# A change to a kernel

A Trainium2 kernel in raw Bass. Each change is traced through the code before it is run; then its result is given, and at the end why.

## The inputs

From the reference program:

~~~python
kernel_name = 'mk_adj_resnorm_d2_adj_r2_05a495'
~~~

The reference program's inputs, by name, type and shape:

~~~text
x: float32 [64, 128, 128]
adj: float32 [128, 128]
L0_gnn_Wg0: float32 [128, 128]
L0_gnn_bg0: float32 [128]
L0_gnn_Wg1: float32 [128, 128]
L0_gnn_bg1: float32 [128]
L0_gnn_Wih: float32 [4, 512, 128]
L0_gnn_Whh: float32 [4, 512, 128]
L0_gnn_bih: float32 [4, 512]
L0_gnn_bhh: float32 [4, 512]
L1_gnn_W1: float32 [256, 128]
L1_gnn_b1: float32 [256]
L1_gnn_g1: float32 [256]
L1_gnn_be1: float32 [256]
L1_gnn_W2: float32 [128, 256]
L1_gnn_b2: float32 [128]
L1_gnn_g2: float32 [128]
L1_gnn_be2: float32 [128]
~~~

## The kernel

This version passes the check below. Parts that the changes do not touch are left out, as marked.

~~~python
import concourse.bass as bass
from concourse import mybir
from concourse.alu_op_type import AluOpType as ALU
from contextlib import ExitStack
F32 = mybir.dt.float32
F32R = mybir.dt.float32r
ACT = mybir.ActivationFunctionType
AX = mybir.AxisListType
B, T, D = 64, 128, 128
HID = 256
HALVES = HID // D
GATES = 4
I, F, G, O = range(GATES)
SKIPS = 4
NB = 4
COLS = NB * T
SLOTS = 2
CHUNKS = B // NB
EPS = 1e-5
FUNCS = {I: ACT.Sigmoid, F: ACT.Sigmoid, G: ACT.Tanh, O: ACT.Sigmoid}
ROW_BIH, ROW_BHH = 0, SKIPS * GATES
ROW_BG0 = 2 * SKIPS * GATES
# ... lines 23 to 28 left out
NROWS = ROW_BE2 + 1
def lstm_plan(p):
    windows = T // p
    per_chunk = 8 if windows % 16 == 0 else 7
    return per_chunk, windows // (per_chunk * SLOTS)
def gates_of(step):
    return [I, G, O] if step == 0 else [I, G, F, O]
def need(engine, counter, value):
    if not (isinstance(value, int) and value <= 0):
        engine.wait_ge(counter, value)
def at_chunk(j, stage):
    c = j - stage
    return None if isinstance(c, int) and not 0 <= c < CHUNKS else c
def pipelined(engine, lag, unroll, iteration):
    first = -(-(lag + SLOTS) // unroll) * unroll
    for j in range(first):
        iteration(j, j % unroll)
    with engine.Fori(first, CHUNKS - unroll + 1, unroll) as j:
        for n in range(unroll):
            iteration(j + n, n)
    for j in range(CHUNKS, CHUNKS + lag):
        iteration(j, j % unroll)
def build(nc, x, adj, Wg0, bg0, Wg1, bg1, Wih, Whh, bih, bhh, W1, b1, g1, be1, W2, b2, g2, be2, out):
# ... lines 52 to 54 left out
    with kept:
        def sb(name, shape, dt=F32, where=kept):
            return where.enter_context(nc.sbuf_tensor(name, shape, dt))
        def sem(name):
            return kept.enter_context(nc.semaphore(name))
        H_hi = sb("H_hi", [128, T, B], F32R)
        H_lo = sb("H_lo", [128, T, B], F32R)
        ident = sb("ident", [128, 128])
# ... lines 63 to 67 left out
        bank = [kept.enter_context(nc.psum_tensor(f"bank{n}", [128, COLS], F32)) for n in range(8)]
# ... lines 69 to 78 left out
def first_gnn(nc, sb, sem, mem, bank, x_v, adj, Wg0, bg0, Wg1, bg1, Wih, Whh, bih, bhh, W1, b1, g1, be1,
# ... lines 80 to 82 left out
    NG = len(P1_GATES)
    def tile(name, shape, dt=F32):
        return sb(name, shape, dt, mem)
# ... lines 86 to 96 left out
    ones = tile("ones", [128, 128])
    agg_bias = tile("agg_bias", [128, 1, T])
    rows = tile("rows", [NROWS, D])
    w1_nat = tile("w1_nat", [128, HALVES, D])
    w2_nat = tile("w2_nat", [128, HALVES, D])
    GROUPS = [(0, 0)] + [(p, k) for p in range(1, SKIPS) for k in range(2)]
# ... lines 103 to 119 left out
    ones_made = sem("ones_made")
# ... lines 121 to 128 left out
    agg_made, agg_out = sem("agg_made"), sem("agg_out")
# ... lines 130 to 136 left out
    P_ADJ, P_ROWS, P_W, P_HAT, P_LSTM = 1, 2, 3, 4, 5
    LATE = {CHUNKS + k: (1 + 2 * k, 2 + 2 * k) for k in range(len(GROUPS) // 2)}
    def group_bank(n):
        return agg_bank if n and n % 2 == 0 else spare
    def by_gate(ap):
        return ap.rearrange("p (g d) -> p g d", g=GATES)
    with nc.Block() as block:
        @block.sync
        def _(sp):
            sp.dma_start(adj_sb[:, :], adj).then_inc(adj_in, 16)
            for k in range(SLOTS):
                sp.dma_start(xs[k][:, :, :], x_v[:, k * NB:(k + 1) * NB, :]).then_inc(x_in[k], 16)
            sp.dma_start(wg0[:, :], Wg0).then_inc(wg_in, 16)
            sp.dma_start(wg1[:, :], Wg1).then_inc(wg_in, 16)
            sp.dma_start(bg1_row[:, :], bg1.rearrange("(o d) -> o d", o=1)).then_inc(wg_in, 16)
            sp.dma_start(w1_nat[:, :, :], W1.rearrange("(n h) d -> h n d", n=HALVES)).then_inc(small_in, 16)
            sp.dma_start(w2_nat[:, :, :], W2.rearrange("o (n h) -> o n h", n=HALVES)).then_inc(small_in, 16)
            with sp.Fori(SLOTS, CHUNKS - SLOTS + 1, SLOTS) as c:
                for k in range(SLOTS):
                    sp.wait_ge(agg_made, c + (k - SLOTS + 1))
                    sp.dma_start(xs[k][:, :, :], x_v[:, bass.ds((c + k) * NB, NB), :]).then_inc(x_in[k], 16)
        @block.gpsimd
        def _(pool):
            nc.gpsimd.memset(ident[:, :], 0.0).then_inc(ident_zero, 1)
            nc.gpsimd.memset(ones[:, :], 1.0).then_inc(ones_made, 1)
            pool.wait_ge(ident_zero, 1)
            nc.gpsimd.affine_select(out=ident[:, :], in_=ident[:, :], compare_op=ALU.not_equal, fill=1.0, base=0,
                                    pattern=[[-1, 128]], channel_multiplier=1).then_inc(ident_made, 1)
        @block.tensor
        def _(pe):
            def weight_group(n):
                pe.wait_ge(w_in[n], 16)
                need(pe, prep_lo, n - 1)
                for g in range(GATES):
                    last = nc.tensor.transpose(group_bank(n)[:, g * D:(g + 1) * D], w_nat[n][:, g, :], ident[:, :])
                last.then_inc(prep_made, 1)
# ... lines 173 to 238 left out
        def _(act):
            for n, (p, k) in enumerate(GROUPS):
                if n == 1:
                    act.dma_start(rows[ROW_BIH:ROW_BHH, :], bih.rearrange("p (g h) -> (p g) h", g=GATES)).then_inc(rows_in, 16)
                    act.dma_start(rows[ROW_BHH:ROW_BG0, :], bhh.rearrange("p (g h) -> (p g) h", g=GATES)).then_inc(rows_in, 16)
                    for row, v, size in ((ROW_BG0, bg0, 1), (ROW_B1, b1, HALVES), (ROW_G1, g1, HALVES), (ROW_BE1, be1, HALVES),
                                         (ROW_B2, b2, 1), (ROW_G2, g2, 1), (ROW_BE2, be2, 1)):
                        act.dma_start(rows[row:row + size, :], v.rearrange("(n h) -> n h", n=size)).then_inc(rows_in, 16)
                act.dma_start(w_nat[n][:, :, :], (Wih, Whh)[k][p].rearrange("(g h) d -> h g d", g=GATES)).then_inc(w_in[n], 16)
            def weight_group(n):
                p, k = GROUPS[n]
                act.wait_ge(prep_made, P_LSTM + n)
                nc.scalar.copy(w_hi[p][k][:, :, :], by_gate(group_bank(n)[:, :])).then_inc(prep_hi, 1)
            def early(j):
                if j == 0:
                    act.wait_ge(dve_prep, 5)
                    nc.scalar.activation(degs[:, 6:7], degs[:, 4:5], ACT.Sqrt).then_inc(root_out, 1)
                if j == 1:
                    act.wait_ge(prep_made, P_W)
                    nc.scalar.copy(w1T[:, :, :], bank[2][:, 0:2 * D].rearrange("p (n d) -> p n d", n=HALVES))
                    nc.scalar.copy(w2T[:, :, :], bank[2][:, 2 * D:4 * D].rearrange("p (n d) -> p n d", n=HALVES)).then_inc(act_prep, 1)
                if j == 2:
                    weight_group(0)
            act.wait_ge(prep_made, P_ADJ)
            nc.scalar.copy(adjT[:, :], bank[0][:, 0:T]).then_inc(act_prep, 1)
            nc.scalar.copy(bg1_all[:, 0, :], bank[0][:, 128:256])
            nc.scalar.copy(a_normT[:, :], bank[0][:, 256:384]).then_inc(act_prep, 1)
            def iteration(j, n):
                lstm = at_chunk(j, CELL)
                if lstm is not None:
                    need(act, state_made, lstm)
                    for k, g in enumerate(P1_GATES):
                        act.wait_ge(gates_made, lstm * NG + (k + 1))
                        nc.scalar.activation(gate[g][:, :], gate_bank[g][:, :], FUNCS[g],
                                             bias=gate_bias[:, g:g + 1]).then_inc(gates_out, 1)
                c, k = at_chunk(j, H2), (n - H2) % SLOTS
                if c is not None:
                    act.wait_ge(h2_made, c + 1)
                    nc.scalar.activation(h2_hi[k][:, :], h2_bank[:, :], ACT.Relu).then_inc(h2_hi_out, 1)
                if lstm is not None:
                    act.wait_ge(cell_made, lstm + 1)
                    nc.scalar.activation(cell_tanh[:, :], cell[:, :], ACT.Tanh).then_inc(tanh_out, 1)
                c = at_chunk(j, H1)
                if c is not None:
                    act.wait_ge(pre1_out, c + 1)
                    nc.scalar.activation(h1[:, :, :], pre1[:, :, :], ACT.Relu).then_inc(h1_out, 1)
                c = at_chunk(j, AGG)
                if c is not None:
                    act.wait_ge(agg_made, c + 1)
                    nc.scalar.copy(agg[:, :], agg_bank[:, :]).then_inc(agg_out, 1)
                if isinstance(j, int):
                    early(j)
                    for n in LATE.get(j, ()):
                        weight_group(n)
            pipelined(act, CELL, SLOTS, iteration)
# ... lines 294 to 296 left out
            def step(ins):
                done[0] += 1
                ins.then_inc(dve_prep, 1)
                dve.wait_ge(dve_prep, done[0])
            def weight_group(n):
                p, k = GROUPS[n]
                dve.wait_ge(prep_hi, n + 1)
                nc.vector.tensor_tensor(w_lo[p][k][:, :, :], by_gate(group_bank(n)[:, :]), w_hi[p][k][:, :, :].bitcast(F32),
                                        ALU.subtract).then_inc(prep_lo, 1)
# ... lines 306 to 368 left out
def lstms(nc, sb, sem, mem, bank, H_hi, H_lo, gate_bias, w_hi, w_lo):
# ... lines 370 to 384 left out
    START = 2
# ... lines 386 to 392 left out
    def positions(buf, i, p, per_chunk, x, step):
        first = i * (SLOTS * per_chunk) + x * per_chunk
        grouped = buf[:, 0:T // p * p, :].rearrange("d (w s) b -> d w s b", s=p)
        return grouped[:, bass.ds(first, per_chunk), step, :]
    def earlier(i, p):
        covered, read = (SLOTS * lstm_plan(q)[0] * q for q in (p - 1, p))
        return i * (read // covered) + -(-read // covered)
    with nc.Block() as block:
        @block.gpsimd
        def _(pool):
            for counters in (gates_made, gates_out, cell_made, tanh_out, state_out, forgot, split):
                for x in range(SLOTS):
                    pool.sem_inc(counters[x], START)
        @block.tensor
        def _(pe):
            for p, per_chunk, iters, at, per in plan:
                n = per_chunk * B
                with pe.Fori(0, iters) as i:
                    if p > 2:
                        _, _, _, at0, per0 = plan[p - 3]
                        for y in range(SLOTS):
                            pe.wait_ge(state_out[y], earlier(i, p) * per0["steps"] + at0["steps"])
                    gate_no = 0
                    for step in range(p):
                        gates = gates_of(step)
                        for x in range(SLOTS):
                            pe.wait_ge(gates_out[x], i * per["gates"] + (at["gates"] + gate_no))
                            in_hi = positions(H_hi, i, p, per_chunk, x, step)
                            in_lo = positions(H_lo, i, p, per_chunk, x, step)
                            for g in gates:
                                ps = bank[x * GATES + g][:, 0:n]
                                nc.tensor.matmul(ps, w_hi[p - 1][0][:, g, :], in_hi, start=True, stop=False)
                                nc.tensor.matmul(ps, w_hi[p - 1][0][:, g, :], in_lo, start=False, stop=False)
                                last = nc.tensor.matmul(ps, w_lo[p - 1][0][:, g, :], in_hi, start=False, stop=step == 0)
                                if step == 0:
                                    last.then_inc(gates_made[x], 1)
                        if step > 0:
                            for x in range(SLOTS):
                                pe.wait_ge(state_out[x], i * per["steps"] + (at["steps"] + step))
                                for g in gates:
                                    ps = bank[x * GATES + g][:, 0:n]
                                    nc.tensor.matmul(ps, w_hi[p - 1][1][:, g, :], state_hi[x][:, 0:n], start=False, stop=False)
                                    nc.tensor.matmul(ps, w_hi[p - 1][1][:, g, :], state_lo[x][:, 0:n], start=False, stop=False)
                                    nc.tensor.matmul(ps, w_lo[p - 1][1][:, g, :], state_hi[x][:, 0:n],
                                                     start=False, stop=True).then_inc(gates_made[x], 1)
                        gate_no += len(gates)
        @block.scalar
        def _(act):
            for p, per_chunk, iters, at, per in plan:
                n = per_chunk * B
                def gate_functions(i, x, step, gate_no, which):
                    for k in which:
                        g, j = gates_of(step)[k], (p - 1) * GATES + gates_of(step)[k]
                        act.wait_ge(gates_made[x], i * per["gates"] + (at["gates"] + gate_no + k + 1))
                        nc.scalar.activation(act_sb[x][g][:, 0:n], bank[x * GATES + g][:, 0:n], FUNCS[g],
                                             bias=gate_bias[:, j:j + 1]).then_inc(gates_out[x], 1)
                def tanh_of_cell(i, x, step):
                    act.wait_ge(cell_made[x], i * per["steps"] + (at["steps"] + step + 1))
                    nc.scalar.activation(cell_tanh[x][:, 0:n], cell[x][:, 0:n], ACT.Tanh).then_inc(tanh_out[x], 1)
                with act.Fori(0, iters) as i:
                    gate_no = 0
                    for step in range(p):
                        count = len(gates_of(step))
                        for x in range(SLOTS):
                            if step == 0:
                                act.wait_ge(split[x], i * (2 * per["steps"]) + (2 * (at["steps"] - START) + START - 1))
                            gate_functions(i, x, step, gate_no, range(2))
                            if x > 0:
                                tanh_of_cell(i, x - 1, step)
                            gate_functions(i, x, step, gate_no, range(2, count))
                        tanh_of_cell(i, SLOTS - 1, step)
                        gate_no += count
        @block.vector
        def _(dve):
            base_forgot = START
            for p, per_chunk, iters, at, per in plan:
                n = per_chunk * B
                per_forgot = 2 * (p - 1)
                def cell_input(i, x, step, gate_no):
                    gate = act_sb[x]
                    dve.wait_ge(gates_out[x], i * per["gates"] + (at["gates"] + gate_no + 2))
                    target, counter = (cell[x], cell_made[x]) if step == 0 else (cell_in[x], forgot[x])
                    nc.vector.tensor_tensor(target[:, 0:n], gate[I][:, 0:n], gate[G][:, 0:n], ALU.mult).then_inc(counter, 1)
                def cell_update(i, x, step, gate_no):
                    gate = act_sb[x]
                    dve.wait_ge(gates_out[x], i * per["gates"] + (at["gates"] + gate_no + 3))
                    nc.vector.tensor_tensor(cell[x][:, 0:n], gate[F][:, 0:n], cell[x][:, 0:n], ALU.mult).then_inc(forgot[x], 1)
                    dve.wait_ge(forgot[x], i * per_forgot + (base_forgot + 2 * step))
                    nc.vector.tensor_tensor(cell[x][:, 0:n], cell[x][:, 0:n], cell_in[x][:, 0:n], ALU.add).then_inc(cell_made[x], 1)
                def new_state(i, x, step, gate_no):
                    dve.wait_ge(gates_out[x], i * per["gates"] + (at["gates"] + gate_no + len(gates_of(step))))
                    dve.wait_ge(tanh_out[x], i * per["steps"] + (at["steps"] + step + 1))
                    nc.vector.tensor_tensor(state[x][:, 0:n], act_sb[x][O][:, 0:n], cell_tanh[x][:, 0:n],
                                            ALU.mult).then_inc(split[x], 1)
                def split_state(i, x, step):
                    if step == p - 1:
                        to_hi = positions(H_hi, i, p, per_chunk, x, step)
                        to_lo = positions(H_lo, i, p, per_chunk, x, step)
                        st = state[x][:, 0:n].rearrange("p (w b) -> p w b", b=B)
                    else:
                        to_hi, to_lo, st = state_hi[x][:, 0:n], state_lo[x][:, 0:n], state[x][:, 0:n]
                    done = i * (2 * per["steps"]) + 2 * (at["steps"] - START + step) + START
                    dve.wait_ge(split[x], done + 1)
                    nc.vector.tensor_copy(to_hi, st).then_inc(split[x], 1)
                    dve.wait_ge(split[x], done + 2)
                    nc.vector.tensor_tensor(to_lo, st, to_hi.bitcast(F32), ALU.subtract).then_inc(state_out[x], 1)
                with dve.Fori(0, iters) as i:
                    gate_no = 0
                    for step in range(p):
                        for x in range(SLOTS):
                            cell_input(i, x, step, gate_no)
                            if x > 0:
                                new_state(i, x - 1, step, gate_no)
                            if step > 0:
                                cell_update(i, x, step, gate_no)
                            if x > 0:
                                split_state(i, x - 1, step)
                        new_state(i, SLOTS - 1, step, gate_no)
                        split_state(i, SLOTS - 1, step)
                        gate_no += len(gates_of(step))
                base_forgot += iters * per_forgot
def second_gnn(nc, sb, sem, mem, bank, x_v, out_v, H_hi, H_lo, ident, a_hatT, w1T, w2T, cols):
    x1 = sb("x1", [128, B, D])
    hid = [sb(f"hid{n}", [128, B * T]) for n in range(HALVES)]
    o_all = hid[0]
    RING = 4
    xr = [sb(f"xr{k}", [128, NB, D]) for k in range(SLOTS)]
    h_sum = [sb(f"h_sum{k}", [128, NB, T]) for k in range(SLOTS)]
    res = [sb(f"res{k}", [128, NB, D]) for k in range(SLOTS)]
    normed = [sb(f"normed{k}", [128, NB, D]) for k in range(RING)]
    hh = [sb(f"hh{k}", [128, HALVES, COLS]) for k in range(SLOTS)]
    agg = [hh[k][:, 0, :] for k in range(SLOTS)]
    y = h_sum
    st = [sb(f"st{k}", [128, NB, 6]) for k in range(SLOTS)]
    sums = [sb(f"sums{k}", [128, NB, 2]) for k in range(SLOTS)]
    diff, sqdiff, mean, var_sum, root, rstd, shift_row = (
        [sb(f"{n}{k}", [128, NB, 1]) for k in range(SLOTS)]
        for n in ("diff", "sqdiff", "mean", "var_sum", "root", "rstd", "shift_row"))
    eps = sb("eps", [128, 1])
    warm = sb("warm", [128, 1])
    bst = [sb(f"bst{n}", [128, CHUNKS, 6]) for n in range(3)]
    bmv = sb("bmv", [128, 3, 2])
    broot, brs, scale, mshift, shift = (sb(n, [128, 3, 1]) for n in ("broot", "brs", "scale", "mshift", "shift"))
    xr_in = [sem(f"xr_in{k}") for k in range(SLOTS)]
    stored = [sem(f"stored{k}") for k in range(RING)]
    eps_made, bn_root, bn_step, bn1_done, bn2_done = (sem(n) for n in ("eps_made", "bn_root", "bn_step", "bn1_done", "bn2_done"))
    hsum_out, hT_made, res_out = (sem(n) for n in ("hsum_out", "hT_made", "res_out"))
    x1_kept = [sem(f"x1_kept{k}") for k in range(SLOTS)]
    st_out, sums_out, sqdiff_out, var_out, root_out, rstd_out, shift_out, part_a, part_b = (
        sem(n) for n in ("st_out", "sums_out", "sqdiff_out", "var_out", "ln_root_out", "rstd_out", "shift_out", "part_a", "part_b"))
    agg_made, agg_out, hid_made, hid_out, bst_out = (sem(n) for n in ("agg2_made", "agg2_out", "hid_made", "hid_out", "bst_out"))
    hh_out, o_made, o_out, ost_out = (sem(n) for n in ("hh_out", "o_made", "o_out", "ost_out"))
    y_out, yT_made, res2_out = (sem(n) for n in ("y_out", "yT_made", "res2_out"))
    TURN, LN, LN_END, AGG, HIDDEN, STATS = range(6)
    def ln_start(dve, c, past, k):
        for b in range(NB):
            last = nc.vector.bn_stats(st[k][:, b, :], res[k][:, b, :])
        last.then_inc(st_out, 1)
        dve.wait_ge(st_out, c + (past + 1))
        nc.vector.tensor_tensor(sums[k][:, :, :], st[k][:, :, 1:3], st[k][:, :, 4:6], ALU.add)
        nc.vector.tensor_tensor(diff[k][:, :, 0], st[k][:, :, 1], st[k][:, :, 4], ALU.subtract).then_inc(sums_out, 1)
        dve.wait_ge(sums_out, c + (past + 1))
        nc.vector.tensor_scalar(mean[k][:, :, 0], sums[k][:, :, 0], 0.5, None, ALU.mult)
        nc.vector.scalar_tensor_tensor(out=sqdiff[k][:, :, 0], in0=diff[k][:, :, 0], scalar=D / 4, in1=diff[k][:, :, 0],
                                       op0=ALU.mult, op1=ALU.mult).then_inc(sqdiff_out, 1)
        dve.wait_ge(sqdiff_out, c + (past + 1))
        nc.vector.tensor_tensor(var_sum[k][:, :, 0], sqdiff[k][:, :, 0], sums[k][:, :, 1], ALU.add).then_inc(var_out, 1)
    def ln_root(act, c, past, k):
        act.wait_ge(var_out, c + (past + 1))
        nc.scalar.activation(root[k][:, :, 0], var_sum[k][:, :, 0], ACT.Sqrt, bias=eps[:, 0:1], scale=1.0 / D).then_inc(root_out, 1)
    def ln_scale(dve, c, past, k):
        dve.wait_ge(root_out, c + (past + 1))
        nc.vector.reciprocal(rstd[k][:, :, 0], root[k][:, :, 0]).then_inc(rstd_out, 1)
        dve.wait_ge(rstd_out, c + (past + 1))
        nc.vector.scalar_tensor_tensor(out=shift_row[k][:, :, 0], in0=mean[k][:, :, 0], scalar=-1.0, in1=rstd[k][:, :, 0],
                                       op0=ALU.mult, op1=ALU.mult).then_inc(shift_out, 1)
    def ln_by_act(act, c, past, k, target, batches):
        act.wait_ge(shift_out, c + (past + 1))
        for b in batches:
            last = nc.scalar.activation(target[:, b, :], res[k][:, b, :], ACT.Identity, bias=shift_row[k][:, b, :],
                                        scale=rstd[k][:, b, :])
        last.then_inc(part_a, 1)
    def ln_by_dve(k, target, batches):
        for b in batches:
            last = nc.vector.tensor_scalar(target[:, b, :], res[k][:, b, :], mean[k][:, b, 0:1], rstd[k][:, b, 0:1],
                                           ALU.subtract, ALU.mult)
        last.then_inc(part_b, 1)
    ACT1, DVE1 = range(0, 3), range(3, NB)
    ACT3, DVE3 = range(0, 3), range(3, NB)
    def batch_norm(dve, count, which, gain, bias, done):
        lo, hi = which[0], which[-1] + 1
        for n in which:
            last = nc.vector.bn_aggr(bmv[:, n, :], bst[n][:, :, :].rearrange("p c s -> p (c s)"))
        last.then_inc(bn_step, 1)
        dve.wait_ge(bn_root, count // 4 + 1)
        nc.vector.reciprocal(brs[:, lo:hi, 0], broot[:, lo:hi, 0]).then_inc(bn_step, 1)
        dve.wait_ge(bn_step, count + 2)
        nc.vector.tensor_tensor(scale[:, lo:hi, 0], brs[:, lo:hi, 0], gain, ALU.mult).then_inc(bn_step, 1)
        dve.wait_ge(bn_step, count + 3)
        nc.vector.tensor_tensor(mshift[:, lo:hi, 0], bmv[:, lo:hi, 0], scale[:, lo:hi, 0], ALU.mult).then_inc(bn_step, 1)
        dve.wait_ge(bn_step, count + 4)
        nc.vector.tensor_tensor(shift[:, lo:hi, 0], bias, mshift[:, lo:hi, 0], ALU.subtract).then_inc(done, 1)
    def columns(c):
        return bass.ds(c * COLS, COLS)
    def batches_of(c):
        return bass.ds(c * NB, NB)
    with nc.Block() as block:
        @block.sync
        def _(sp):
            def keep(c, k):
                sp.wait_ge(part_a, c + 1)
                sp.wait_ge(part_b, c + 1)
                sp.dma_start(x1[:, batches_of(c), :], normed[k][:, :, :]).then_inc(x1_kept[k], 16)
            for k in range(SLOTS):
                sp.dma_start(xr[k][:, :, :], x_v[:, k * NB:(k + 1) * NB, :]).then_inc(xr_in[k], 16)
            with sp.Fori(SLOTS, CHUNKS - SLOTS + 1, SLOTS) as c:
                for k in range(SLOTS):
                    sp.wait_ge(res_out, c + (k - SLOTS + 1))
                    sp.dma_start(xr[k][:, :, :], x_v[:, batches_of(c + k), :]).then_inc(xr_in[k], 16)
                    keep(c + (k - SLOTS), k)
            for c in range(CHUNKS - SLOTS, CHUNKS):
                keep(c, c % SLOTS)
            with sp.Fori(0, CHUNKS - RING + 1, RING) as c:
                for k in range(RING):
                    sp.wait_ge(part_a, c + (CHUNKS + k + 1))
                    sp.wait_ge(part_b, c + (CHUNKS + k + 1))
                    sp.dma_start(out_v[:, batches_of(c + k), :], normed[k][:, :, :]).then_inc(stored[k], 16)
            for k in range(RING):
                sp.wait_ge(stored[k], 16 * (CHUNKS // RING) + 16)
        @block.gpsimd
        def _(pool):
            for k in range(RING):
                pool.sem_inc(stored[k], 16)
            nc.gpsimd.memset(eps[:, :], EPS).then_inc(eps_made, 1)
            def sum_parts(c, n):
                k = n % SLOTS
                need(pool, hT_made, c + (1 - SLOTS))
                nc.gpsimd.tensor_tensor(h_sum[k][:, :, :].rearrange("p b t -> p t b"), H_hi[:, :, batches_of(c)].bitcast(F32),
                                        H_lo[:, :, batches_of(c)].bitcast(F32), ALU.add).then_inc(hsum_out, 1)
            pipelined(pool, 0, SLOTS, sum_parts)
        @block.tensor
        def _(pe):
            def first_pass(j, n):
                c, k = at_chunk(j, AGG), (n - AGG) % SLOTS
                if c is not None:
                    pe.wait_ge(part_a, c + 1)
                    pe.wait_ge(part_b, c + 1)
                    need(pe, agg_out, c + (1 - SLOTS))
                    for b in range(NB):
                        last = nc.tensor.matmul(bank[2 + k][:, b * T:(b + 1) * T], normed[k][:, b, :], a_hatT[:, :], start=True, stop=True)
                    last.then_inc(agg_made, 1)
                c, k = at_chunk(j, HIDDEN), (n - HIDDEN) % SLOTS
                if c is not None:
                    pe.wait_ge(agg_out, c + 1)
                    need(pe, hid_out, c + (1 - SLOTS))
                    for h in range(HALVES):
                        last = nc.tensor.matmul(bank[4 + 2 * k + h][:, :], w1T[:, h, :], agg[k], start=True, stop=True)
                    last.then_inc(hid_made, 1)
                c, k = at_chunk(j, TURN), (n - TURN) % SLOTS
                if c is not None:
                    pe.wait_ge(hsum_out, c + 1)
                    need(pe, res_out, c + (1 - SLOTS))
                    for b in range(NB):
                        last = nc.tensor.transpose(bank[k][:, b * D:(b + 1) * D], h_sum[k][:, b, :], ident[:, :])
                    last.then_inc(hT_made, 1)
            def second_pass(c, n):
                k = n % SLOTS
                pe.wait_ge(hh_out, c + 1)
                need(pe, o_out, c + (1 - SLOTS))
                for h in range(HALVES):
                    last = nc.tensor.matmul(bank[k][:, :], w2T[:, h, :], hh[k][:, h, :], start=h == 0, stop=h == HALVES - 1)
                last.then_inc(o_made, 1)
            def third_pass(c, n):
                k = n % SLOTS
                pe.wait_ge(y_out, c + 1)
                need(pe, res2_out, c + (1 - SLOTS))
                for b in range(NB):
                    last = nc.tensor.transpose(bank[2 + k][:, b * D:(b + 1) * D], y[k][:, b, :], ident[:, :])
                last.then_inc(yT_made, 1)
            pipelined(pe, HIDDEN, SLOTS, first_pass)
            pipelined(pe, 0, SLOTS, second_pass)
            pipelined(pe, 0, SLOTS, third_pass)
        @block.scalar
        def _(act):
            act.wait_ge(eps_made, 1)
            nc.scalar.activation(warm[:, :], eps[:, :], ACT.Sqrt)
            def first_pass(j, n):
                c, k = at_chunk(j, AGG), (n - AGG) % SLOTS
                if c is not None:
                    act.wait_ge(agg_made, c + 1)
                    nc.scalar.copy(agg[k], bank[2 + k][:, :]).then_inc(agg_out, 1)
                c, k = at_chunk(j, LN_END), (n - LN_END) % SLOTS
                if c is not None:
                    ln_by_act(act, c, 0, k, normed[k], ACT1)
                c, k = at_chunk(j, HIDDEN), (n - HIDDEN) % SLOTS
                if c is not None:
                    act.wait_ge(hid_made, c + 1)
                    for h in range(HALVES):
                        last = nc.scalar.activation(hid[h][:, columns(c)], bank[4 + 2 * k + h][:, :],
                                                    ACT.Identity, bias=cols[:, ROW_B1 + h:ROW_B1 + h + 1])
                    last.then_inc(hid_out, 1)
                c, k = at_chunk(j, LN), (n - LN) % SLOTS
                if c is not None:
                    ln_root(act, c, 0, k)
            def second_pass(c, n):
                k = n % SLOTS
                need(act, o_made, c + (1 - SLOTS))
                for h in range(HALVES):
                    last = nc.scalar.activation(hh[k][:, h, :], hid[h][:, columns(c)],
                                                ACT.Relu, bias=shift[:, h, :], scale=scale[:, h, :])
                last.then_inc(hh_out, 1)
            def third_pass(j, n):
                c, k = at_chunk(j, TURN), (n - TURN) % SLOTS
                if c is not None:
                    need(act, yT_made, c + (1 - SLOTS))
                    nc.scalar.activation(y[k][:, :, :].rearrange("p b t -> p (b t)"), o_all[:, columns(c)],
                                         ACT.Identity, bias=shift[:, 2, :], scale=scale[:, 2, :]).then_inc(y_out, 1)
                c, k, ring = at_chunk(j, LN_END), (n - LN_END) % SLOTS, (n - LN_END) % RING
                if c is not None:
                    ln_by_act(act, c, CHUNKS, k, normed[ring], ACT3)
                c, k = at_chunk(j, LN), (n - LN) % SLOTS
                if c is not None:
                    ln_root(act, c, CHUNKS, k)
            pipelined(act, HIDDEN, SLOTS, first_pass)
            act.wait_ge(bn_step, 1)
            nc.scalar.activation(broot[:, 0:2, 0], bmv[:, 0:2, 1], ACT.Sqrt, bias=eps[:, 0:1]).then_inc(bn_root, 1)
            act.wait_ge(bn1_done, 1)
            pipelined(act, 0, SLOTS, second_pass)
            act.wait_ge(bn_step, 5)
            nc.scalar.activation(broot[:, 2:3, 0], bmv[:, 2:3, 1], ACT.Sqrt, bias=eps[:, 0:1]).then_inc(bn_root, 1)
            act.wait_ge(bn2_done, 1)
            pipelined(act, LN_END, RING, third_pass)
        @block.vector
        def _(dve):
            def first_pass(j, n):
                c, k = at_chunk(j, LN), (n - LN) % SLOTS
                if c is not None:
                    dve.wait_ge(hT_made, c + 1)
                    dve.wait_ge(xr_in[k], (c - k) * (16 // SLOTS) + 16)
                    need(dve, part_a, c + (1 - SLOTS))
                    nc.vector.tensor_tensor(res[k][:, :, :], bank[k][:, :].rearrange("p (b d) -> p b d", b=NB),
                                            xr[k][:, :, :], ALU.add).then_inc(res_out, 1)
                c, k = at_chunk(j, LN_END), (n - LN_END) % SLOTS
                if c is not None:
                    need(dve, x1_kept[k], (c - k) * (16 // SLOTS))
                    need(dve, agg_made, c + (1 - SLOTS))
                    ln_scale(dve, c, 0, k)
                    ln_by_dve(k, normed[k], DVE1)
                c, k = at_chunk(j, LN), (n - LN) % SLOTS
                if c is not None:
                    dve.wait_ge(res_out, c + 1)
                    ln_start(dve, c, 0, k)
                c = at_chunk(j, STATS)
                if c is not None:
                    dve.wait_ge(hid_out, c + 1)
                    for h in range(HALVES):
                        last = nc.vector.bn_stats(bst[h][:, bass.ds(c, 1), :].rearrange("p c s -> p (c s)"), hid[h][:, columns(c)])
                    last.then_inc(bst_out, 1)
            def second_pass(c, n):
                k = n % SLOTS
                dve.wait_ge(o_made, c + 1)
                nc.vector.tensor_scalar(o_all[:, columns(c)], bank[k][:, :], cols[:, ROW_B2:ROW_B2 + 1], None, ALU.add).then_inc(o_out, 1)
                dve.wait_ge(o_out, c + 1)
                nc.vector.bn_stats(bst[2][:, bass.ds(c, 1), :].rearrange("p c s -> p (c s)"), o_all[:, columns(c)]).then_inc(ost_out, 1)
            def third_pass(j, n):
                c, k = at_chunk(j, LN), (n - LN) % SLOTS
                if c is not None:
                    dve.wait_ge(yT_made, c + 1)
                    need(dve, part_a, c + (CHUNKS + 1 - SLOTS))
                    nc.vector.tensor_tensor(res[k][:, :, :], bank[2 + k][:, :].rearrange("p (b d) -> p b d", b=NB),
                                            x1[:, batches_of(c), :], ALU.add).then_inc(res2_out, 1)
                c, k, ring = at_chunk(j, LN_END), (n - LN_END) % SLOTS, (n - LN_END) % RING
                if c is not None:
                    dve.wait_ge(stored[ring], (c - ring) * (16 // RING) + 16)
                    ln_scale(dve, c, CHUNKS, k)
                    ln_by_dve(k, normed[ring], DVE3)
                c, k = at_chunk(j, LN), (n - LN) % SLOTS
                if c is not None:
                    dve.wait_ge(res2_out, c + 1)
                    ln_start(dve, c, CHUNKS, k)
            pipelined(dve, STATS, SLOTS, first_pass)
            dve.wait_ge(bst_out, CHUNKS)
            batch_norm(dve, 0, [0, 1], cols[:, ROW_G1:ROW_G1 + 2], cols[:, ROW_BE1:ROW_BE1 + 2], bn1_done)
            pipelined(dve, 0, SLOTS, second_pass)
            dve.wait_ge(ost_out, CHUNKS)
            batch_norm(dve, 4, [2], cols[:, ROW_G2:ROW_G2 + 1], cols[:, ROW_BE2:ROW_BE2 + 1], bn2_done)
            for k in range(SLOTS):
                dve.wait_ge(x1_kept[k], 16 * (CHUNKS // SLOTS))
            pipelined(dve, LN_END, RING, third_pass)
_INS = ["x", "adj", "L0_gnn_Wg0", "L0_gnn_bg0", "L0_gnn_Wg1", "L0_gnn_bg1", "L0_gnn_Wih", "L0_gnn_Whh", "L0_gnn_bih",
        "L0_gnn_bhh", "L1_gnn_W1", "L1_gnn_b1", "L1_gnn_g1", "L1_gnn_be1", "L1_gnn_W2", "L1_gnn_b2", "L1_gnn_g2",
        "L1_gnn_be2"]
def kernel(**inputs):
# ... lines 786 to 791 left out
    for name in _INS:
        a = _np.ascontiguousarray(inputs[name])
        arrays[f"in_{name}_dram"] = a
        args.append(nc.dram_tensor(f"in_{name}_dram", a.shape, _mybir.dt.from_np(a.dtype), kind="ExternalInput").ap())
    args.append(nc.dram_tensor("out_dram", (B, T, D), _mybir.dt.float32, kind="ExternalOutput").ap())
# ... lines 797 to 800 left out
~~~

## The check

Each version is built for the chip and then run in the instruction-level simulator with its race detector on. The run must end, and the outputs must be finite and agree with the reference within bounds. A version can fail by a data race, a semaphore race, a deadlock, NaN or inf, wrong values, a read of memory that it has not written, or a refusal by the build. The simulator fills memory that was never written with NaN and refuses most reads of bytes that still belong to an earlier tile. The race detector takes semaphore waits and drains, with what follows from them, as order. Queue order serves between TensorE's matmuls and transposes, except in the row-tile case below; on another engine it does not order a compute instruction's write after an earlier compute instruction's read, whatever the distance. It also counts as data races, when nothing orders them, two engines on one PSUM bank and 32-partition quadrant, reads included; two matmuls from different row tiles of one tiling mode into one bank and quadrant; and two Pool instructions in which different Q7 cores both read or both write the same 16 partitions, the cores being counted from each operand's start partition. A wait on an engine's compute instruction covers its earlier compute instructions. Most reads of SBUF or PSUM bytes last written under another tensor's name are refused, padding included.

## Change 1, to the kernel above

~~~diff
--- before.py
+++ after.py
@@ -522,19 +522,23 @@
     normed = [sb(f"normed{k}", [128, NB, D]) for k in range(RING)]
     hh = [sb(f"hh{k}", [128, HALVES, COLS]) for k in range(SLOTS)]
     agg = [hh[k][:, 0, :] for k in range(SLOTS)]
-    y = h_sum
-    st = [sb(f"st{k}", [128, NB, 6]) for k in range(SLOTS)]
-    sums = [sb(f"sums{k}", [128, NB, 2]) for k in range(SLOTS)]
+    x1_plus = h_sum
+    st = [sb(f"st{k}", [128, NB, 6]) for k in range(RING)]
+    sums = [sb(f"sums{k}", [128, NB, 2]) for k in range(RING)]
     diff, sqdiff, mean, var_sum, root, rstd, shift_row = (
-        [sb(f"{n}{k}", [128, NB, 1]) for k in range(SLOTS)]
+        [sb(f"{n}{k}", [128, NB, 1]) for k in range(RING)]
         for n in ("diff", "sqdiff", "mean", "var_sum", "root", "rstd", "shift_row"))
     eps = sb("eps", [128, 1])
     warm = sb("warm", [128, 1])
+    ones = sb("ones2", [128, 128])
+    diag_scale, diag_shift = sb("diag_scale", [128, D]), sb("diag_shift", [128, D])
+    shift_all = sb("shift_all", [128, 1, D])
     bst = [sb(f"bst{n}", [128, CHUNKS, 6]) for n in range(3)]
     bmv = sb("bmv", [128, 3, 2])
     broot, brs, scale, mshift, shift = (sb(n, [128, 3, 1]) for n in ("broot", "brs", "scale", "mshift", "shift"))
     xr_in = [sem(f"xr_in{k}") for k in range(SLOTS)]
     stored = [sem(f"stored{k}") for k in range(RING)]
+    ones_made = sem("ones2_made")
     eps_made, bn_root, bn_step, bn1_done, bn2_done = (sem(n) for n in ("eps_made", "bn_root", "bn_step", "bn1_done", "bn2_done"))
     hsum_out, hT_made, res_out = (sem(n) for n in ("hsum_out", "hT_made", "res_out"))
     x1_kept = [sem(f"x1_kept{k}") for k in range(SLOTS)]
@@ -542,41 +546,53 @@
         sem(n) for n in ("st_out", "sums_out", "sqdiff_out", "var_out", "ln_root_out", "rstd_out", "shift_out", "part_a", "part_b"))
     agg_made, agg_out, hid_made, hid_out, bst_out = (sem(n) for n in ("agg2_made", "agg2_out", "hid_made", "hid_out", "bst_out"))
     hh_out, o_made, o_out, ost_out = (sem(n) for n in ("hh_out", "o_made", "o_out", "ost_out"))
-    y_out, yT_made, res2_out = (sem(n) for n in ("y_out", "yT_made", "res2_out"))
+    diags_made, shift_all_made, shift_all_out, plus_out, mix_made = (
+        sem(n) for n in ("diags_made", "shift_all_made", "shift_all_out", "plus_out", "mix_made"))
     TURN, LN, LN_END, AGG, HIDDEN, STATS = range(6)
-    def ln_start(dve, c, past, k):
+    MIX, START, END_DVE, END_ACT = range(4)
+    def ln_stats(dve, c, past, k, rows):
         for b in range(NB):
-            last = nc.vector.bn_stats(st[k][:, b, :], res[k][:, b, :])
+            last = nc.vector.bn_stats(st[k][:, b, :], rows(b))
         last.then_inc(st_out, 1)
+    def ln_sums(dve, c, past, k):
         dve.wait_ge(st_out, c + (past + 1))
         nc.vector.tensor_tensor(sums[k][:, :, :], st[k][:, :, 1:3], st[k][:, :, 4:6], ALU.add)
         nc.vector.tensor_tensor(diff[k][:, :, 0], st[k][:, :, 1], st[k][:, :, 4], ALU.subtract).then_inc(sums_out, 1)
+    def ln_mean(dve, c, past, k):
         dve.wait_ge(sums_out, c + (past + 1))
         nc.vector.tensor_scalar(mean[k][:, :, 0], sums[k][:, :, 0], 0.5, None, ALU.mult)
         nc.vector.scalar_tensor_tensor(out=sqdiff[k][:, :, 0], in0=diff[k][:, :, 0], scalar=D / 4, in1=diff[k][:, :, 0],
                                        op0=ALU.mult, op1=ALU.mult).then_inc(sqdiff_out, 1)
+    def ln_var(dve, c, past, k):
         dve.wait_ge(sqdiff_out, c + (past + 1))
         nc.vector.tensor_tensor(var_sum[k][:, :, 0], sqdiff[k][:, :, 0], sums[k][:, :, 1], ALU.add).then_inc(var_out, 1)
     def ln_root(act, c, past, k):
         act.wait_ge(var_out, c + (past + 1))
         nc.scalar.activation(root[k][:, :, 0], var_sum[k][:, :, 0], ACT.Sqrt, bias=eps[:, 0:1], scale=1.0 / D).then_inc(root_out, 1)
-    def ln_scale(dve, c, past, k):
+    def ln_rstd(dve, c, past, k):
         dve.wait_ge(root_out, c + (past + 1))
         nc.vector.reciprocal(rstd[k][:, :, 0], root[k][:, :, 0]).then_inc(rstd_out, 1)
+    def ln_shift(dve, c, past, k):
         dve.wait_ge(rstd_out, c + (past + 1))
         nc.vector.scalar_tensor_tensor(out=shift_row[k][:, :, 0], in0=mean[k][:, :, 0], scalar=-1.0, in1=rstd[k][:, :, 0],
                                        op0=ALU.mult, op1=ALU.mult).then_inc(shift_out, 1)
-    def ln_by_act(act, c, past, k, target, batches):
+    def ln_by_act(act, c, past, k, rows, target, batches):
         act.wait_ge(shift_out, c + (past + 1))
         for b in batches:
-            last = nc.scalar.activation(target[:, b, :], res[k][:, b, :], ACT.Identity, bias=shift_row[k][:, b, :],
+            last = nc.scalar.activation(target[:, b, :], rows(b), ACT.Identity, bias=shift_row[k][:, b, :],
                                         scale=rstd[k][:, b, :])
         last.then_inc(part_a, 1)
-    def ln_by_dve(k, target, batches):
+    def ln_by_dve(k, rows, target, batches):
         for b in batches:
-            last = nc.vector.tensor_scalar(target[:, b, :], res[k][:, b, :], mean[k][:, b, 0:1], rstd[k][:, b, 0:1],
+            last = nc.vector.tensor_scalar(target[:, b, :], rows(b), mean[k][:, b, 0:1], rstd[k][:, b, 0:1],
                                            ALU.subtract, ALU.mult)
         last.then_inc(part_b, 1)
+    def res_rows(k):
+        return lambda b: res[k][:, b, :]
+    def mix_bank(ring):
+        return bank[RING + ring]
+    def mix_rows(ring):
+        return lambda b: mix_bank(ring)[:, b * D:(b + 1) * D]
     ACT1, DVE1 = range(0, 3), range(3, NB)
     ACT3, DVE3 = range(0, 3), range(3, NB)
     def batch_norm(dve, count, which, gain, bias, done):
@@ -624,12 +640,23 @@
             for k in range(RING):
                 pool.sem_inc(stored[k], 16)
             nc.gpsimd.memset(eps[:, :], EPS).then_inc(eps_made, 1)
+            nc.gpsimd.memset(ones[:, :], 1.0).then_inc(ones_made, 1)
             def sum_parts(c, n):
                 k = n % SLOTS
                 need(pool, hT_made, c + (1 - SLOTS))
                 nc.gpsimd.tensor_tensor(h_sum[k][:, :, :].rearrange("p b t -> p t b"), H_hi[:, :, batches_of(c)].bitcast(F32),
                                         H_lo[:, :, batches_of(c)].bitcast(F32), ALU.add).then_inc(hsum_out, 1)
+            def plus_shift(c, n):
+                k = n % SLOTS
+                need(pool, mix_made, c + (1 - SLOTS))
+                nc.gpsimd.tensor_tensor(x1_plus[k][:, :, :], x1[:, batches_of(c), :],
+                                        shift_all[:, :, :].to_broadcast([128, NB, D]), ALU.add).then_inc(plus_out, 1)
             pipelined(pool, 0, SLOTS, sum_parts)
+            pool.wait_ge(hT_made, CHUNKS)
+            for k in range(SLOTS):
+                pool.wait_ge(x1_kept[k], 16 * (CHUNKS // SLOTS))
+            pool.wait_ge(shift_all_out, 1)
+            pipelined(pool, 0, SLOTS, plus_shift)
         @block.tensor
         def _(pe):
             def first_pass(j, n):
@@ -662,16 +689,22 @@
                 for h in range(HALVES):
                     last = nc.tensor.matmul(bank[k][:, :], w2T[:, h, :], hh[k][:, h, :], start=h == 0, stop=h == HALVES - 1)
                 last.then_inc(o_made, 1)
-            def third_pass(c, n):
-                k = n % SLOTS
-                pe.wait_ge(y_out, c + 1)
-                need(pe, res2_out, c + (1 - SLOTS))
+            def third_pass(c):
+                ring, k = c % RING, c % SLOTS
+                need(pe, part_a, c + (CHUNKS + 1 - RING))
+                need(pe, part_b, c + (CHUNKS + 1 - RING))
                 for b in range(NB):
-                    last = nc.tensor.transpose(bank[2 + k][:, b * D:(b + 1) * D], y[k][:, b, :], ident[:, :])
-                last.then_inc(yT_made, 1)
+                    nc.tensor.matmul(mix_rows(ring)(b), o_all[:, c * COLS + b * T:c * COLS + (b + 1) * T], diag_scale[:, :], start=b == 0, stop=False)
+                pe.wait_ge(plus_out, c + 1)
+                nc.tensor.matmul(mix_bank(ring)[:, :], ident[:, :], x1_plus[k][:, :, :].rearrange("p b d -> p (b d)"),
+                                 start=False, stop=True).then_inc(mix_made, 1)
             pipelined(pe, HIDDEN, SLOTS, first_pass)
             pipelined(pe, 0, SLOTS, second_pass)
-            pipelined(pe, 0, SLOTS, third_pass)
+            pe.wait_ge(ones_made, 1)
+            pe.wait_ge(diags_made, 1)
+            nc.tensor.matmul(bank[2][:, 0:D], ones[:, :], diag_shift[:, :], start=True, stop=True).then_inc(shift_all_made, 1)
+            for c in range(CHUNKS):
+                third_pass(c)
         @block.scalar
         def _(act):
             act.wait_ge(eps_made, 1)
@@ -683,7 +716,10 @@
                     nc.scalar.copy(agg[k], bank[2 + k][:, :]).then_inc(agg_out, 1)
                 c, k = at_chunk(j, LN_END), (n - LN_END) % SLOTS
                 if c is not None:
-                    ln_by_act(act, c, 0, k, normed[k], ACT1)
+                    ln_by_act(act, c, 0, k, res_rows(k), normed[k], ACT1)
+                c, k = at_chunk(j, LN), (n - LN) % SLOTS
+                if c is not None:
+                    ln_root(act, c, 0, k)
                 c, k = at_chunk(j, HIDDEN), (n - HIDDEN) % SLOTS
                 if c is not None:
                     act.wait_ge(hid_made, c + 1)
@@ -691,9 +727,6 @@
                         last = nc.scalar.activation(hid[h][:, columns(c)], bank[4 + 2 * k + h][:, :],
                                                     ACT.Identity, bias=cols[:, ROW_B1 + h:ROW_B1 + h + 1])
                     last.then_inc(hid_out, 1)
-                c, k = at_chunk(j, LN), (n - LN) % SLOTS
-                if c is not None:
-                    ln_root(act, c, 0, k)
             def second_pass(c, n):
                 k = n % SLOTS
                 need(act, o_made, c + (1 - SLOTS))
@@ -702,17 +735,13 @@
                                                 ACT.Relu, bias=shift[:, h, :], scale=scale[:, h, :])
                 last.then_inc(hh_out, 1)
             def third_pass(j, n):
-                c, k = at_chunk(j, TURN), (n - TURN) % SLOTS
-                if c is not None:
-                    need(act, yT_made, c + (1 - SLOTS))
-                    nc.scalar.activation(y[k][:, :, :].rearrange("p b t -> p (b t)"), o_all[:, columns(c)],
-                                         ACT.Identity, bias=shift[:, 2, :], scale=scale[:, 2, :]).then_inc(y_out, 1)
-                c, k, ring = at_chunk(j, LN_END), (n - LN_END) % SLOTS, (n - LN_END) % RING
-                if c is not None:
-                    ln_by_act(act, c, CHUNKS, k, normed[ring], ACT3)
-                c, k = at_chunk(j, LN), (n - LN) % SLOTS
-                if c is not None:
-                    ln_root(act, c, CHUNKS, k)
+                c, ring = at_chunk(j, END_ACT), (n - END_ACT) % RING
+                if c is not None:
+                    act.wait_ge(part_b, c + (CHUNKS + 1))
+                    ln_by_act(act, c, CHUNKS, ring, mix_rows(ring), normed[ring], ACT3)
+                c, ring = at_chunk(j, START), (n - START) % RING
+                if c is not None:
+                    ln_root(act, c, CHUNKS, ring)
             pipelined(act, HIDDEN, SLOTS, first_pass)
             act.wait_ge(bn_step, 1)
             nc.scalar.activation(broot[:, 0:2, 0], bmv[:, 0:2, 1], ACT.Sqrt, bias=eps[:, 0:1]).then_inc(bn_root, 1)
@@ -720,34 +749,44 @@
             pipelined(act, 0, SLOTS, second_pass)
             act.wait_ge(bn_step, 5)
             nc.scalar.activation(broot[:, 2:3, 0], bmv[:, 2:3, 1], ACT.Sqrt, bias=eps[:, 0:1]).then_inc(bn_root, 1)
-            act.wait_ge(bn2_done, 1)
-            pipelined(act, LN_END, RING, third_pass)
+            act.wait_ge(shift_all_made, 1)
+            nc.scalar.copy(shift_all[:, 0, :], bank[2][:, 0:D]).then_inc(shift_all_out, 1)
+            pipelined(act, END_ACT, RING, third_pass)
         @block.vector
         def _(dve):
             def first_pass(j, n):
-                c, k = at_chunk(j, LN), (n - LN) % SLOTS
-                if c is not None:
-                    dve.wait_ge(hT_made, c + 1)
-                    dve.wait_ge(xr_in[k], (c - k) * (16 // SLOTS) + 16)
-                    need(dve, part_a, c + (1 - SLOTS))
+                start, k = at_chunk(j, LN), (n - LN) % SLOTS
+                end, e = at_chunk(j, LN_END), (n - LN_END) % SLOTS
+                stats = at_chunk(j, STATS)
+                def hidden_stats(h):
+                    if stats is not None:
+                        ins = nc.vector.bn_stats(bst[h][:, bass.ds(stats, 1), :].rearrange("p c s -> p (c s)"), hid[h][:, columns(stats)])
+                        if h == HALVES - 1:
+                            ins.then_inc(bst_out, 1)
+                if stats is not None:
+                    dve.wait_ge(hid_out, stats + 1)
+                hidden_stats(0)
+                if end is not None:
+                    need(dve, x1_kept[e], (end - e) * (16 // SLOTS))
+                    need(dve, agg_made, end + (1 - SLOTS))
+                    ln_rstd(dve, end, 0, e)
+                if start is not None:
+                    dve.wait_ge(hT_made, start + 1)
+                    dve.wait_ge(xr_in[k], (start - k) * (16 // SLOTS) + 16)
+                    need(dve, part_a, start + (1 - SLOTS))
                     nc.vector.tensor_tensor(res[k][:, :, :], bank[k][:, :].rearrange("p (b d) -> p b d", b=NB),
                                             xr[k][:, :, :], ALU.add).then_inc(res_out, 1)
-                c, k = at_chunk(j, LN_END), (n - LN_END) % SLOTS
-                if c is not None:
-                    need(dve, x1_kept[k], (c - k) * (16 // SLOTS))
-                    need(dve, agg_made, c + (1 - SLOTS))
-                    ln_scale(dve, c, 0, k)
-                    ln_by_dve(k, normed[k], DVE1)
-                c, k = at_chunk(j, LN), (n - LN) % SLOTS
-                if c is not None:
-                    dve.wait_ge(res_out, c + 1)
-                    ln_start(dve, c, 0, k)
-                c = at_chunk(j, STATS)
-                if c is not None:
-                    dve.wait_ge(hid_out, c + 1)
-                    for h in range(HALVES):
-                        last = nc.vector.bn_stats(bst[h][:, bass.ds(c, 1), :].rearrange("p c s -> p (c s)"), hid[h][:, columns(c)])
-                    last.then_inc(bst_out, 1)
+                if end is not None:
+                    ln_shift(dve, end, 0, e)
+                    ln_by_dve(e, res_rows(e), normed[e], DVE1)
+                if start is not None:
+                    dve.wait_ge(res_out, start + 1)
+                    ln_stats(dve, start, 0, k, res_rows(k))
+                    ln_sums(dve, start, 0, k)
+                hidden_stats(1)
+                if start is not None:
+                    ln_mean(dve, start, 0, k)
+                    ln_var(dve, start, 0, k)
             def second_pass(c, n):
                 k = n % SLOTS
                 dve.wait_ge(o_made, c + 1)
@@ -755,30 +794,36 @@
                 dve.wait_ge(o_out, c + 1)
                 nc.vector.bn_stats(bst[2][:, bass.ds(c, 1), :].rearrange("p c s -> p (c s)"), o_all[:, columns(c)]).then_inc(ost_out, 1)
             def third_pass(j, n):
-                c, k = at_chunk(j, LN), (n - LN) % SLOTS
-                if c is not None:
-                    dve.wait_ge(yT_made, c + 1)
-                    need(dve, part_a, c + (CHUNKS + 1 - SLOTS))
-                    nc.vector.tensor_tensor(res[k][:, :, :], bank[2 + k][:, :].rearrange("p (b d) -> p b d", b=NB),
-                                            x1[:, batches_of(c), :], ALU.add).then_inc(res2_out, 1)
-                c, k, ring = at_chunk(j, LN_END), (n - LN_END) % SLOTS, (n - LN_END) % RING
-                if c is not None:
-                    dve.wait_ge(stored[ring], (c - ring) * (16 // RING) + 16)
-                    ln_scale(dve, c, CHUNKS, k)
-                    ln_by_dve(k, normed[ring], DVE3)
-                c, k = at_chunk(j, LN), (n - LN) % SLOTS
-                if c is not None:
-                    dve.wait_ge(res2_out, c + 1)
-                    ln_start(dve, c, CHUNKS, k)
+                start, k = at_chunk(j, START), (n - START) % RING
+                end, e = at_chunk(j, END_DVE), (n - END_DVE) % RING
+                if start is not None:
+                    dve.wait_ge(mix_made, start + 1)
+                    ln_stats(dve, start, CHUNKS, k, mix_rows(k))
+                if end is not None:
+                    ln_rstd(dve, end, CHUNKS, e)
+                if start is not None:
+                    ln_sums(dve, start, CHUNKS, k)
+                if end is not None:
+                    dve.wait_ge(stored[e], (end - e) * (16 // RING) + 16)
+                    ln_shift(dve, end, CHUNKS, e)
+                if start is not None:
+                    ln_mean(dve, start, CHUNKS, k)
+                if end is not None:
+                    ln_by_dve(e, mix_rows(e), normed[e], DVE3)
+                if start is not None:
+                    ln_var(dve, start, CHUNKS, k)
             pipelined(dve, STATS, SLOTS, first_pass)
             dve.wait_ge(bst_out, CHUNKS)
             batch_norm(dve, 0, [0, 1], cols[:, ROW_G1:ROW_G1 + 2], cols[:, ROW_BE1:ROW_BE1 + 2], bn1_done)
             pipelined(dve, 0, SLOTS, second_pass)
             dve.wait_ge(ost_out, CHUNKS)
             batch_norm(dve, 4, [2], cols[:, ROW_G2:ROW_G2 + 1], cols[:, ROW_BE2:ROW_BE2 + 1], bn2_done)
+            dve.wait_ge(bn2_done, 1)
+            nc.vector.tensor_scalar(diag_scale[:, :], ident[:, :], scale[:, 2, :], None, ALU.mult)
+            nc.vector.tensor_scalar(diag_shift[:, :], ident[:, :], shift[:, 2, :], None, ALU.mult).then_inc(diags_made, 1)
             for k in range(SLOTS):
                 dve.wait_ge(x1_kept[k], 16 * (CHUNKS // SLOTS))
-            pipelined(dve, LN_END, RING, third_pass)
+            pipelined(dve, END_DVE, RING, third_pass)
 _INS = ["x", "adj", "L0_gnn_Wg0", "L0_gnn_bg0", "L0_gnn_Wg1", "L0_gnn_bg1", "L0_gnn_Wih", "L0_gnn_Whh", "L0_gnn_bih",
         "L0_gnn_bhh", "L1_gnn_W1", "L1_gnn_b1", "L1_gnn_g1", "L1_gnn_be1", "L1_gnn_W2", "L1_gnn_b2", "L1_gnn_g2",
         "L1_gnn_be2"]
~~~

### Trace

1. The diff, hunk by hunk. CHUNKS = 16, SLOTS = 2, RING = 4, COLS = 512.
- Hunk 1: `y` becomes `x1_plus` (alias of `h_sum`); `st`, `sums` and the seven small statistics go from 2 to 4 slots; new tiles `ones2`, `diag_scale`, `diag_shift`, `shift_all`; new semaphore `ones2_made`.
- Hunk 2: `y_out`, `yT_made`, `res2_out` replaced by `diags_made`, `shift_all_made`, `shift_all_out`, `plus_out`, `mix_made`; the layer-norm helpers are split and take `rows(b)`; `mix_bank(ring)` is bank 4 to 7.
- Hunk 3: Pool sets `ones` and runs `plus_shift`.
- Hunk 4: PE makes `shift_all` in bank 2; the third pass becomes five matmuls into the mix bank.
- Hunks 5 to 7: ACT moves `ln_root` ahead of the HIDDEN stage, gets a new third pass, and copies `shift_all`.
- Hunks 8, 9: DVE first pass reordered, third pass reads PSUM, two diagonals are built.

2. Values. `o_all` is [d, (b t)]. `matmul(mix_rows(ring)(b), o_all slice, diag_scale)` gives out[t, d] = o[d, t]·scale[d]. `ones.T @ diag_shift` puts shift[d] in every row. `ident.T @ x1_plus` adds x1 + shift. The sum equals the old `res`. Flags: `start=b == 0` clears the bits of the whole bank on 128 partitions; b = 1..3 find clear bits and overwrite; the last matmul finds all 512 columns set and adds. The Trainium skill, PSUM — Partial Sum Buffer, names this idiom as working for disjoint columns. Output is 512 fp32, one bank.

3. Space and operands. New bytes per partition: 4 × 512 for the four tiles, 192 + 64 + 7 × 32 for the statistics, about 2.5 KiB. The allocations of build and lstms are left out, so no total can be formed. Semaphores grow by three. `plus_shift` touches SBUF only, all operands from partition 0. Each DVE instruction has at most one PSUM input.

4. DVE first pass, deadlock question. Iteration j handles stats = j−5, end = j−2, start = j−1. It needs `hid_out` ≥ j−4 (ACT iteration j−1), `root_out` ≥ j−1 (ACT j−1), `part_a` ≥ j−2 (ACT j−1), `agg_made` ≥ j−3 (PE iteration j−1, first stage), `hT_made` ≥ j (PE j−1, last stage). ACT iteration j needs `shift_out` ≥ j−1 and `var_out` ≥ j from DVE j, then `hid_made` ≥ j−3 from PE j. PE j needs `part_a`, `part_b` ≥ j−2 and `agg_out` ≥ j−3, all from iteration j−1, and `res_out` ≥ j−1 from DVE j−1. Every wait points to an earlier iteration or an earlier stage; no cycle.

5. First-pass write-after-read on DVE. `res[k]` for start is written after DVE read it in `ln_by_dve(start−2)` in iteration j−1. Covering wait: `ln_sums` in j−1 waits `st_out` on a later DVE instruction. `mean[k]` for start: ln_by_dve(start−2) is covered likewise. `st[k]`, `sums[k]`, `diff[k]`, `sqdiff[k]` of start−2: covered by `root_out` ≥ start, which follows `var_out`. `rstd[e]` for end overwrites what ACT read in ln_by_act(end−2), ACT iteration j−2; `root_out` ≥ end+1 comes from ACT iteration j−1 and covers it. `root[k]` on ACT follows `shift_out` ≥ j−1, after the reciprocal of chunk j−3. All closed.

6. Hand-over to the third pass. PE `wait_ge(diags_made, 1)` follows `ost_out` ≥ 16 on DVE, so all `o_all` writes are ordered before PE's reads; it also covers `diag_scale`, the earlier DVE write. `scale[:, 2]`, `shift[:, 2]` follow `dve.wait_ge(bn2_done, 1)`. Bank 2 was last read by ACT's `agg` copy and banks 4 to 7 by ACT's `hid` activations; PE's `hh_out` waits cover both. Pool waits `hT_made` ≥ 16 before reusing `h_sum`, `x1_kept` ≥ 128 (8 DMAs × 16) before reading `x1`, and `shift_all_out` ≥ 1.

7. Removed waits. `act.wait_ge(bn2_done, 1)` is replaced through `shift_all_made`, which follows `diags_made`. The removed `part_a` wait on DVE guarded `res`, unused now. First-pass readers of `normed[0..1]` are the keep DMAs (DVE's `x1_kept` wait; ACT inherits it through `part_b`) and PE's agg matmuls (earlier on PE than `mix_made`).

8. Mix bank, two engines at once? Chunk c uses bank 4 + c%4. PE writes after `part_a`, `part_b` ≥ c+13. For c = 0 that is 13, already met by the first pass; for c = 4 it is 17, third-pass chunk 0, the previous user of bank 4; for c = 15 it is 28, chunk 11. DVE reads after `mix_made` ≥ start+1, in `ln_stats` (iteration c+1) and `ln_by_dve` (iteration c+2). ACT reads in iteration c+3 after `act.wait_ge(part_b, c + (CHUNKS + 1))`, the last DVE read of that bank for chunk c. DVE returns to the bank for c+4 only after `mix_made` ≥ c+5, which follows `part_a` ≥ c+17. PE, DVE and ACT take turns.

9. Third-pass slots. `first` is 4 on DVE ((2+2)/4 rounded up) and 8 on ACT; n = j%4 in both, so ring = c%4. `st[k]`, `sums[k]`, `mean[k]` for start: `mix_made` ≥ start+1 follows `part_b` of start−4, covering DVE's reads; for start < 4 the `bst_out` ≥ 16 and later waits cover the first pass. `rstd[e]`: `root_out` ≥ end+17 is ACT iteration end+1; ln_by_act(end−4) ran in iteration end−1. `ln_by_dve` reads `mean[e]` (covered by `sqdiff_out` in the prior iteration) and `rstd[e]` (`rstd_out` in ln_shift). `var_sum[k]` follows ACT's read of start−4 through `root_out`. `normed[e]`: `stored[e]` ≥ 16 for end = 0, 32 for end = 4, 64 for end = 15; the final SP wait is 80 = 16 + 4 × 16. `x1_plus[k]`: `mix_made` ≥ c−1 is PE's read of c−2, and through `plus_out` Pool's own write.

10. Third-pass liveness. DVE j needs `mix_made` ≥ j, so PE chunk j−1, so `part_a` of chunk j−5 (ACT iteration j−2). It needs `root_out` of j−2 from ACT iteration j−1, which needs `part_b` of j−4 and `var_out` of j−2 from DVE j−2 and j−1. `stored` of end−4 needs ACT iteration j−3. At j = 17: end = 15, root from ACT 16. ACT ends at 18 with chunk 15. No cycle.

11. Semaphore races. Each new counter has one incrementing engine, and the counts continue 17..32 after 16 first-pass increments for `st_out` through `part_b`. PE's third pass is unrolled: 80 matmuls with constant waits.

12. Weighing. No fault follows from the printed lines. What remains unseen is the SBUF total after 2.5 KiB of growth and the builder's handling of `to_broadcast` on Pool; neither can be shown to fail. The riskiest new access is ACT's read of the mix bank beside DVE's read, closed by `act.wait_ge(part_b, c + (CHUNKS + 1))`, with PE's reuse closed by the waits at c+13. The version is expected to pass.

Verdict before the run: it passes the check (chance of passing: 77 in 100).

### Result

The version passed the check.

## Why change 1 passed

A near version failed with a data race:

~~~text
PsumBankConflict: PSUM bank conflict (core 0): Activation READ(bank7) and the earlier DVE READ(bank7) both use PSUM bank 7, partitions 0-31, and nothing orders them: the earlier instruction is DVE instruction #873 and engine Activation is only synchronized with DVE instructions through #872.
[cut]
~~~

From that version to this one:

~~~diff
--- before.py
+++ after.py
@@ -738,4 +738,5 @@
                 c, ring = at_chunk(j, END_ACT), (n - END_ACT) % RING
                 if c is not None:
+                    act.wait_ge(part_b, c + (CHUNKS + 1))
                     ln_by_act(act, c, CHUNKS, ring, mix_rows(ring), normed[ring], ACT3)
                 c, ring = at_chunk(j, START), (n - START) % RING
~~~

The weakest place is the third pass's mix bank, `bank[RING + ring]`, which DVE (`ln_stats`, `ln_by_dve`) and ACT (`ln_by_act`) now both read straight from PSUM. The deciding rule is in the check and in the Trainium skill, PSUM — Partial Sum Buffer: two engines may not use one bank and 32-partition quadrant unordered, reads against reads and disjoint columns included. The message agrees.

`ln_by_act` itself waits only on `shift_out`. In DVE's third pass `ln_shift` comes before `ln_by_dve(e, mix_rows(e), normed[e], DVE3)`, so that wait does not cover DVE's last read of the bank (columns 384 to 511; ACT reads 0 to 383). The line `act.wait_ge(part_b, c + (CHUNKS + 1))` covers it: `ln_by_dve` raises `part_b` to c + 17.

The near version lacks only that line. Its message names an Activation READ and an earlier DVE READ of bank 7 (ring 3), with ACT synchronized through #872 and the read at #873. The DVE read is likely `ln_by_dve`; the message does not name it. In the original kernel both helpers read `res[k]` in SBUF, where these two engines' reads do not conflict.

The pass comes from the simulator; behaviour on the chip is not run.

The trace in hindsight. The forecast was right. Step 8 decided it: it named `act.wait_ge(part_b, c + (CHUNKS + 1))` as the order between DVE's last read of the mix bank and ACT's, the line whose absence fails the near version. A number in step 10 recounts correctly: "`stored` of end−4 needs ACT iteration j−3"; with end = j−2 the chunk is j−6, and ACT finishes chunk c in iteration c+3, which gives j−3. One placement in step 1 is false: it puts ACT's copy of `shift_all` in hunks 5 to 7, but that copy is in hunk 8; nothing later rests on it. Step 3 rested on left-out allocations for the space total. The pass settles both doubts of step 12, SBUF space and `to_broadcast` on Pool, for the build and the simulator.

To carry over. When a change moves the input of two engines from SBUF into one PSUM bank, check that the second engine is ordered after the first engine's last read of that bank for the chunk, for example by a wait on that read or on a later compute instruction of that engine, not only after an earlier instruction of it; disjoint columns and read-only access do not exempt the pair.
